# A change to a kernel

A Trainium2 kernel in Tile for eight cores. Each change is traced through the code before it is run; then its result is given, and at the end why.

## The inputs

From the reference program:

~~~python
kernel_name = 'mk_seq_preln_d2_jaxref_r8_9f8cfd'
~~~

The reference program's inputs, by name, type and shape, before any split over the cores:

~~~text
L0_attn_x: bfloat16 [4, 512, 256]
L0_attn_q_kernel: bfloat16 [16, 256, 128]
L0_attn_kv_kernel: bfloat16 [2, 8, 256, 128]
L0_attn_out_kernel: bfloat16 [16, 128, 256]
L0_attn_q_norm_scale: bfloat16 [128]
L0_attn_k_norm_scale: bfloat16 [128]
L0_ffn_gate_w: bfloat16 [16, 256]
L0_ffn_w1: bfloat16 [16, 352, 256]
L0_ffn_w2: bfloat16 [16, 256, 176]
L0_ffn_shared_w1: bfloat16 [704, 256]
L0_ffn_shared_w2: bfloat16 [256, 352]
L1_attn_Wq: bfloat16 [256, 256]
L1_attn_Wk: bfloat16 [256, 256]
L1_attn_Wv: bfloat16 [256, 256]
L1_attn_Wo: bfloat16 [256, 256]
L1_attn_bo: bfloat16 [256]
L1_ffn_w1: bfloat16 [1024, 256]
L1_ffn_b1: bfloat16 [1024]
L1_ffn_w2: bfloat16 [256, 1024]
L1_ffn_b2: bfloat16 [256]
~~~

## The kernel

This version passes the check below. Parts that the changes do not touch are left out, as marked.

~~~python
import math
import ml_dtypes
import numpy as np
from concourse import bass, mybir
from concourse.libnrt import get_dma_mask_from_physical, logical_to_physical_core_id
BF, F16, F32, I32 = mybir.dt.bfloat16, mybir.dt.float16, mybir.dt.float32, mybir.dt.int32
ACT = mybir.ActivationFunctionType
ALU = mybir.AluOpType
AX = mybir.AxisListType
POOL = mybir.EngineType.Pool
ALL = [list(range(8))]
CORES = ("core_a", "core_b", "hbm")
ATTN_SCALE = 0.08838834764831845
SET_EXP, SET_LN_EXP, SET_GELU, SET_SILU = 0, 6, 10, 18
SUM_LO, SUM_HI = 1e-30, 1e30
def input_shard_spec():
    return {
        "L0_attn_x": (("core_a", "core_b"), None, None),
        "L0_attn_q_kernel": ("hbm", None, None),
        "L0_attn_kv_kernel": (None, "hbm", None, None),
        "L0_attn_out_kernel": ("hbm", None, None),
        "L0_ffn_w1": (CORES, None, None),
        "L0_ffn_w2": (CORES, None, None),
        "L1_ffn_w1": (CORES, None),
        "L1_ffn_w2": (None, CORES),
    }
def _const_tables():
    bf = ml_dtypes.bfloat16
    ident = np.eye(128, dtype=np.float32)
    blk = np.kron(np.eye(2), np.full((64, 64), 1.0 / 128.0)).astype(np.float32)
    p = np.arange(128)[:, None]
    c = np.arange(128)[None, :]
    masks = np.concatenate([(p <= c), (p > c)], axis=1).astype(np.float32)
    negm = np.where(masks > 0, 0.0, -1e30).astype(np.float32)
    frac = np.arange(0, 128, 2, dtype=np.float32) / 128
    ts = np.float32(10000.0) ** frac
    ang = (np.arange(512, dtype=np.float32)[None, :] / ts[:, None]).astype(np.float32)
    cos = np.concatenate([np.cos(ang)] * 2, axis=0)
    sin = np.concatenate([np.sin(ang)] * 2, axis=0)
    big = np.concatenate([ident, blk, masks, negm, negm], axis=1).astype(bf)
    big16 = np.concatenate([ident, cos, sin], axis=1).astype(np.float16)
    flat = np.full((8, 3, 128), 16, np.int64)
    for r in range(8):
        f = np.arange(352)
        flat[r].reshape(-1)[:352] = 2 * r + f // 176
    sel = np.zeros((17, 25, 128), np.float32)
    for k, row in enumerate(flat.reshape(24, 128)):
        sel[row, k, np.arange(128)] = 1.0
    sel[16, 24, :] = 1.0
    return big, big16, sel.reshape(17, 25 * 128).astype(bf)
def _peer(arm, rank):
    phys = logical_to_physical_core_id(arm.logical - arm.logical % 8 + rank)
    return dict(
        pid=phys % 8,
        routing_id=arm.pa.rid,
        dma_engine_mask=get_dma_mask_from_physical(arm.pa.phys, phys),
    )
def kernel(tc, ins, outs):
    nc = tc.nc
    ins = {k: v[:] for k, v in ins.items()}
    V, S, G, P, SY = nc.vector, nc.scalar, nc.gpsimd, nc.tensor, nc.sync
    with tc.high_priority():
        pid = nc.sync.partition_id()
        vhalf = nc.vector.partition_id() % 2
    half = pid % 2
    big_np, big16_np, sel_np = _const_tables()
    big_d = nc.inline_tensor(big_np, name="ktab")
    big16_d = nc.inline_tensor(big16_np, name="ktab16")
    sel_d = nc.inline_tensor(sel_np, name="ksel")
    import contextlib
    with contextlib.ExitStack() as st:
        cp = st.enter_context(tc.sbuf_pool(name="consts", bufs=1))
        def T(shape, dt, name):
            return cp.tile(shape, dt, name=name)
        sp = st.enter_context(tc.sbuf_pool(name="small", bufs=4))
        p0cm = tc.sbuf_pool(name="l0", bufs=1)
        l0p = p0cm.__enter__()
        def T0(shape, dt, name):
            return l0p.tile(shape, dt, name=name)
        def act_table(set_id):
            ld = mybir.InstLoadActFuncSet(name=nc.get_next_instruction_name(), act_func_set_id=set_id, ins=[], outs=[])
            return tc.keep_in_program_order(S.add_instruction(ld))
        act_table(SET_LN_EXP)
        xin = T0([128, 4, 256], BF, "xin")
        xd = ins["L0_attn_x"].rearrange("b t d -> (b t) d")
# ... lines 86 to 95 left out
        SY.dma_start(out=big16[:], in_=big16_d[:, :])
        ident16, cosT, sinT = big16[:, 0:128], big16[:, 128:640], big16[:, 640:1152]
        big = T([128, 1024], BF, "big")
        S.dma_start(out=big[:], in_=big_d[:, :])
        ident, blk, masks = big[:, 0:128], big[:, 128:256], big[:, 256:512]
        negm2 = big[:, 512:1024].rearrange("p (a b) -> p a b", a=2)
        wq = T0([128, 8, 2, 128], BF, "wq")
# ... lines 103 to 111 left out
        sw1 = ins["L0_ffn_shared_w1"].rearrange("(g i) h -> i g h", g=2)
        SY.dma_start(out=nat1[96:128, :, 2, :], in_=sw1[bass.ds(pid * 32, 32)])
        nat2 = T0([128, 2, 384], BF, "nat2")
        for e in range(2):
# ... lines 116 to 119 left out
        sw2 = ins["L0_ffn_shared_w2"].rearrange("(k p) i -> p k i", p=128)
        SY.dma_start(out=nat2[:, :, 352:384], in_=sw2[:, :, bass.ds(pid * 32, 32)])
        f1n = T0([128, 256], BF, "f1n")
        SY.dma_start(out=f1n[:], in_=ins["L1_ffn_w1"])
# ... lines 124 to 131 left out
        wo = T0([128, 8, 256], BF, "wo")
        SY.dma_start(out=wo[:], in_=ins["L0_attn_out_kernel"].rearrange("n h d -> h n d"))
        xown = T([128, 2, 256], BF, "xown")
        SY.dma_start(out=xown[:], in_=xd[bass.ds(half * 256, 256)].rearrange("(t p) d -> p t d", p=128))
        l1w = T([128, 4, 2, 256], BF, "l1w")
        for i, nm in enumerate(("L1_attn_Wq", "L1_attn_Wk", "L1_attn_Wv")):
            SY.dma_start(out=l1w[:, i], in_=ins[nm].rearrange("(p k) c -> p k c", k=2))
        SY.dma_start(out=l1w[:, 3], in_=ins["L1_attn_Wo"].rearrange("(k p) c -> p k c", p=128))
        sel = T([128, 25 * 128], BF, "sel")
        brow = T([128, 1024], BF, "brow")
        ones1 = T([128, 256], BF, "ones1")
        G.memset(ones1[:], 1.0)
        econst = T([128, 2, 16], F32, "econst")
        G.memset(econst[:], math.e)
        onesf = T([128, 128], F32, "onesf")
        G.memset(onesf[:], 1.0)
        epst = T([128, 4], F32, "epst")
        G.memset(epst[:, 0:1], 1e-5)
        G.memset(epst[:, 1:2], 1e-6)
        G.memset(epst[:, 2:3], math.log(ATTN_SCALE))
        gqf = T0([128, 2, 3], F32, "gqf")
        tabs = T0([128, 2, 4, 512], F16, "tabs")
        wpad = T([128, 2, 2, 16, 32], BF, "wpad")
        G.memset(wpad[:], 0.0)
        G.memset(brow[:], 0.0)
        G.memset(sel[:], 0.0)
        SY.dma_start(out=sel[0:17, :], in_=sel_d[:, :])
        SY.dma_start(out=brow[0:1, :], in_=ins["L1_ffn_b1"].unsqueeze(0))
        bob2 = T([128, 2, 256], BF, "bob2")
        SY.dma_start(out=bob2[:, 0, :], in_=ins["L1_attn_bo"].unsqueeze(0).to_broadcast([128, 256]))
        SY.dma_start(out=bob2[:, 1, :], in_=ins["L1_ffn_b2"].unsqueeze(0).to_broadcast([128, 256]))
        va = T([128, 4, 4, 129], F16, "va")
        G.memset(va[:, :, :, 128:129], 1.0)
        every = T([128, 8, 2822], BF, "every")
        slot = T0([128, 2822], BF, "slot")
        wc = T([128, 2, 2, 96], BF, "wc")
        w2c = T([128, 256], BF, "w2c")
        gT = T([128, 2, 16], BF, "gT")
        xnT = T0([128, 2, 512], F16, "xnT")
        qT = T0([128, 4, 2, 512], F16, "qT")
# ... lines 172 to 174 left out
        PT = T0([128, 4, 4, 2, 256], BF, "PT")
        enc = T0([128, 4, 8, 128], F16, "enc")
        rca = T([128, 32], F32, "rca")
        prec = T([128, 2, 256], F16, "prec")
        x1 = T([128, 2, 256], F32, "x1")
        x2 = T([128, 2, 256], F32, "x2")
        xlT = T([128, 2, 256], F16, "xlT")
        xpT = T([128, 2, 256], F16, "xpT")
        def layer_norm(src, ntile, dst, psum, tag, dstT, step=1):
            dT = dstT.rearrange("p k (t c) -> p k t c", c=128)
            for t0 in range(0, ntile, step):
                mv = sp.tile([128, step, 2], F32, name="mv", tag=f"mv{step}")
                for t in range(step):
                    bs = sp.tile([128, 6], F32, name="bs")
                    V.bn_stats(bs[:], src[:, t0 + t, :])
                    V.bn_aggr(mv[:, t, :], bs[:])
                rs = sp.tile([128, step], F32, name="rs", tag=f"rs{step}")
                S.activation(rs[:], mv[:, :, 1], ACT.Ln, bias=epst[:, 0:1])
                S.activation(rs[:], rs[:], ACT.Exp, scale=-0.5)
                for t in range(step):
                    V.tensor_scalar(dst[:, t0 + t, :], src[:, t0 + t, :], mv[:, t, 0:1], rs[:, t : t + 1], op0=ALU.subtract, op1=ALU.mult)
                pt = psum.tile([128, 2, step, 128], F16, name="lnT", tag=tag[(t0 // step) % len(tag)])
                for t in range(step):
                    for k in range(2):
                        P.transpose(pt[:, k, t, :], dst[:, t0 + t, k::2], ident16)
                V.tensor_copy(dT[:, :, t0 : t0 + step, :], pt[:])
        def unsafe_flag(rcp, n, psum, tag, bufs=1):
            ok = sp.tile([128, n], F32, name="ok", tag=f"ok{n}")
            V.tensor_scalar(ok[:], rcp, SUM_HI, None, op0=ALU.is_le)
            cnt = sp.tile([128, 1], F32, name="cnt")
            V.scalar_tensor_tensor(ok[:], rcp, SUM_LO, ok[:], op0=ALU.is_ge, op1=ALU.mult)
            V.tensor_reduce(cnt[:], ok[:], axis=AX.X, op=ALU.add)
            ps = psum.tile([1, 1], F32, name="flg", tag=tag, bufs=bufs)
            P.matmul(ps[:], lhsT=cnt[:], rhs=onesf[:, 0:1], start=True, stop=True)
            fl = sp.tile([1, 1], I32, name="fl")
            V.tensor_scalar(fl[:], ps[:], 128.0 * n - 0.5, None, op0=ALU.is_lt)
            return nc.values_load(fl[:], min_val=0, max_val=1)
        with tc.psum_pool(name="ps0", bufs=1, reuse_waits="tile") as ps0, tc.sbuf_pool(name="w0", bufs=2, reuse_waits="tile") as wp:
            def pt(shape, dt, tag, bufs=1):
                return ps0.tile(shape, dt, name=tag, tag=tag, bufs=bufs)
            xn = T0([128, 4, 256], F16, "xn")
            mv = T0([128, 4, 2], F32, "mv0")
            rs = T0([128, 4], F32, "rs0")
            wkr = T0([128, 2, 2, 2, 2, 64], BF, "wkr")
            wqr = T0([128, 4, 2, 2, 2, 64], BF, "wqr")
# ... lines 220 to 222 left out
            def first(key, shape, dt, bufs):
                if key not in tl:
                    tl[key] = wp.tile(shape, dt, name=key[0], bufs=bufs)
                return tl[key]
            def TB(e, i, c):
                col = (0, 1, 0, 2)[c]
                src = sinT if c >= 2 else cosT
                sc_ = gqf[:, i, (0, 1, 0, 2)[c] : (0, 1, 0, 2)[c] + 1]
                if e is S:
                    S.activation(tabs[:, i, c, :], src, ACT.Copy, scale=sc_)
                else:
                    e.tensor_scalar(tabs[:, i, c, :], src, sc_, None, op0=ALU.mult)
            def AR(e, n):
                for s in range(2):
                    if n < 2:
                        V.tensor_copy(wkr[:, n, s], wk[:, 2 * n : 2 * n + 2, :, 64 * s : 64 * s + 64].rearrange("p i k c -> p k i c"))
                    else:
                        n0 = 4 * ((n - 2) // 2) + n % 2
                        V.tensor_copy(wqr[:, n - 2, s], wq[:, n0 : n0 + 3 : 2, :, 64 * s : 64 * s + 64].rearrange("p i k c -> p k i c"))
            def PJ(e, n, s):
                w = wkr[:, n] if n < 2 else wqr[:, n - 2]
                if s == 0:
                    tl["pj", n] = pt([128, 2, 512], F32, "sc", 2)
                for k in range(2):
                    P.matmul(tl["pj", n][:, s, :], lhsT=w[:, s, k].rearrange("p i c -> p (i c)"), rhs=xnT[:, k, :], start=k == 0, stop=k == 1)
            def CP(e, n, s):
                S.copy(first(("qs", n), [128, 2, 512], F16, 4)[:, s, :], tl["pj", n][:, s, :])
            def SQ(e, n, s):
                qs, sq = tl["qs", n][:, s, :], first(("sq", n), [128, 2, 512], BF, 5)[:, s, :]
                if e is S:
                    S.activation(sq, qs, ACT.Square)
                else:
                    e.tensor_tensor(sq, qs, qs, op=ALU.mult)
            def rot(n):
                return (1, kT[:, n]) if n < 2 else (0, qT[:, n - 2])
            def RU(e, n):
                gi, dst = rot(n)
                V.tensor_tensor(dst, tl["qs", n][:], tabs[:, gi, 0:2, :], op=ALU.mult)
            def RW(e, n):
                gi, dst = rot(n)
                for s in range(2):
                    V.tensor_tensor(first(("w", n), [128, 2, 512], F16, 4)[:, 1 - s, :], tl["qs", n][:, s, :], tabs[:, gi, 2 + s, :], op=ALU.mult)
            def RA(e, n):
                gi, dst = rot(n)
                V.tensor_tensor(dst, dst, tl["w", n][:], op=ALU.add)
            def SSK(e, n):
                tl["ssk", n] = pt([128, 8], F32, "a", 4)
                for j in range(4):
                    for s in range(2):
                        P.matmul(tl["ssk", n][:, 2 * j : 2 * j + 2], lhsT=tl["sq", n][:, s, 128 * j : 128 * j + 128], rhs=blk[:, 0::64], start=s == 0, stop=s == 1)
            def RK(e, n):
                r = rk[:, 8 * n : 8 * n + 8]
                S.activation(r, tl["ssk", n][:], ACT.Ln, bias=epst[:, 1:2])
                S.activation(r, r, ACT.Exp, scale=-0.5, bias=epst[:, 2:3])
            def SS(e, n):
                tl["ss", n] = pt([128, 512], F32, "a", 4)
                for s in range(2):
                    P.matmul(tl["ss", n][:], lhsT=blk, rhs=tl["sq", n][:, s, :], start=s == 0, stop=s == 1)
            def LN(e, n):
                S.activation(tl["ss", n][:], tl["ss", n][:], ACT.Ln, bias=epst[:, 1:2])
            def EX(e, n):
                tl["r", n] = wp.tile([128, 512], F16, name="r", bufs=2)
                S.activation(tl["r", n][:], tl["ss", n][:], ACT.Exp, scale=-0.5)
            def QS(e, n):
                dst = qT[:, n - 2]
                V.tensor_tensor(dst, dst, tl["r", n][:].unsqueeze(1).to_broadcast([128, 2, 512]), op=ALU.mult)
            def VP(e, j):
                tl["v", j] = pt([128, 512], F32, "a", 4)
                for k in range(2):
                    P.matmul(tl["v", j][:], lhsT=xnT[:, k, 128 * j : 128 * j + 128], rhs=wv[:, :, k, :], start=k == 0, stop=k == 1)
            def VC(e, j):
                S.copy(va[:, j, :, 0:128], tl["v", j][:].rearrange("p (g h) -> p g h", g=4))
# ... lines 295 to 303 left out
            def WT(e, b):
                tl["wt", b] = pt([128, 8, 128], BF, "a", 4)
                for i, blck in enumerate(blocks[8 * b : 8 * b + 8]):
                    P.transpose(tl["wt", b][:, i, :], blck, ident)
            def WC(e, b):
                n = len(blocks[8 * b : 8 * b + 8])
                S.copy(slot[:, b * 1024 : b * 1024 + n * 128], tl["wt", b][:, 0:n, :].rearrange("p a b -> p (a b)"))
            def LW(e):
                tl["lw"] = tp = pt([128, 8, 128], BF, "a", 4)
                for g in range(2):
                    for k in range(2):
                        P.transpose(tp[:, g * 2 + k, 0:96], natc[0:96, g, k::2], ident[0:96, 0:96])
                for hh in range(2):
                    P.transpose(tp[0:96, 4 + hh, :], natc2[:, hh, :], ident)
                for k in range(2):
                    P.transpose(tp[:, 6 + k, 0:16], gwn[:, k::2], ident[0:16, 0:16])
            def LC(e):
                tp = tl["lw"]
                V.tensor_copy(wc[:].rearrange("p g k c -> p (g k) c"), tp[:, 0:4, 0:96])
                V.tensor_copy(w2c[0:96, :], tp[0:96, 4:6, :].rearrange("p a b -> p (a b)"))
                V.tensor_copy(gT[:], tp[:, 6:8, 0:16])
            def WS(e, c):
                if c == 0:
                    V.tensor_reduce(fa[:, 0:1], f1n[:], axis=AX.X, op=ALU.add, apply_absolute_value=True)
                    V.tensor_reduce(fa[:, 1:2], f2n[:], axis=AX.XY, op=ALU.add, apply_absolute_value=True)
                    return
                for c in range(3):
                    term = slot[:, 2816 + 2 * c : 2818 + 2 * c]
                    e.tensor_copy(term, fa[:])
                    if c < 2:
                        e.tensor_tensor(fa[:], fa[:], term, op=ALU.subtract)
            def BC(e):
                with tc.collective(replica_groups=ALL, shared_outs=[every[:]], sems=1) as cc:
                    (recv,) = cc.sems
                    inc = cc.remote_dma_broadcast_einops(every[:], slot[:], remote_sem=recv, repeat="R p f -> S p R f")
                    cc.wait_inc(recv, inc, acquire=[every[:]])
            def SC(e, kp, j):
                nq = 256 if j < 3 else 128
                tl["sc", kp, j] = sc = pt([128, 2, 2, 256], F32, "sc", 2)
                for h in range(2):
                    for s in range(2):
                        for i in range(2):
                            b = slice(64 * i, 64 * i + 64)
                            P.matmul(sc[:, i, h, 0:nq], lhsT=kT[b, kp, s, 128 * j : 128 * j + 128], rhs=qT[b, 2 * kp + h, s, 128 * j : 128 * j + nq], start=s == 0, stop=s == 1)
            def XP(e, kp, j, i):
                nq = 256 if j < 3 else 128
                S.activation(PT[:, 2 * kp + i, j, :, 0:nq], tl["sc", kp, j][:, i, :, 0:nq], ACT.Exp, scale=rk[:, kp * 8 + j * 2 + i : kp * 8 + j * 2 + i + 1])
            def MK(e, kp, j, i):
                nq = 256 if j < 3 else 128
                pt_ = PT[:, 2 * kp + i, j, :, 0:nq]
                e.tensor_tensor(pt_, pt_, masks[:, 0:nq].unsqueeze(1).to_broadcast([128, 2, nq]), op=ALU.mult)
            def PV(e, kp, t, i):
                g = 2 * kp + i
                js = [j for j in (t - 1, t) if j >= 0]
                tl["o", t, g] = o = pt([128, 2, 129], F32, "a", 4)
                for h in range(2):
                    for j in js:
                        P.matmul(o[:, h, :], lhsT=PT[:, g, j, h, (t - j) * 128 : (t - j) * 128 + 128], rhs=va[:, j, g, :], start=j == js[0], stop=j == js[-1])
            def RC(e, kp, t, i):
                g = 2 * kp + i
                V.reciprocal(rca[:, t * 8 + 2 * g : t * 8 + 2 * g + 2], tl["o", t, g][:, :, 128])
            def EN(e, kp, t, i):
                g = 2 * kp + i
                rc = rca[:, t * 8 + 2 * g : t * 8 + 2 * g + 2]
                V.tensor_tensor(enc[:, t, 2 * g : 2 * g + 2, :], tl["o", t, g][:, :, 0:128], rc.unsqueeze(2).to_broadcast([128, 2, 128]), op=ALU.mult)
            def ET(e, a, t):
                tl["et", a, t] = pt([128, 4, 128], F16, "a", 4)
                for n in range(4):
                    P.transpose(tl["et", a, t][:, n, :], enc[:, t, 4 * a + n, :], ident16)
            def EC(e, a, t):
                (S.copy if e is S else V.tensor_copy)(enc[:, t, 4 * a : 4 * a + 4], tl["et", a, t][:])
            def OP(e, a, t):
                if a == 0:
                    ops = tl["op", t] = pt([128, 256], F32, "a", 4)
                    ops = ops[:]
                else:
                    if t == 0:
                        tl["ops"] = pt([128, 4, 256], F32, "sc", 2)
                    ops = tl["ops"][:, t, :]
                for n in range(4 * a, 4 * a + 4):
                    P.matmul(ops, lhsT=enc[:, t, n, :], rhs=wo[:, n, :], start=n == 4 * a, stop=n == 4 * a + 3)
            def OC(e, t):
                (S.copy if e is S else V.tensor_copy)(partA[:, t, :], tl["op", t][:])
            def X0(e):
                V.tensor_tensor(x1[:], partA[:, bass.ds(vhalf * 2, 2), :], xown[:], op=ALU.add)
            def FL(e, c):
                if c == 0:
                    ok = sp.tile([128, 32], F32, name="ok")
                    V.tensor_scalar(ok[:], rca[:], SUM_HI, None, op0=ALU.is_le)
                    tl["cnt"] = sp.tile([128, 1], F32, name="cnt")
                    V.scalar_tensor_tensor(ok[:], rca[:], SUM_LO, ok[:], op0=ALU.is_ge, op1=ALU.mult)
                    V.tensor_reduce(tl["cnt"][:], ok[:], axis=AX.X, op=ALU.add)
                elif c == 1:
                    tl["fl"] = pt([1, 1], F32, "a", 4)
                    P.matmul(tl["fl"][:], lhsT=tl["cnt"][:], rhs=onesf[:, 0:1], start=True, stop=True)
                else:
                    tl["flag"] = sp.tile([1, 1], I32, name="fl")
                    V.tensor_scalar(tl["flag"][:], tl["fl"][:], 128.0 * 32 - 0.5, None, op0=ALU.is_lt)
            def SD(e):
                V.tensor_tensor(send[:], partA[:, bass.ds((1 - vhalf) * 2, 2), :], tl["ops"][:, bass.ds((1 - vhalf) * 2, 2), :], op=ALU.add)
            fns = dict(TB=TB, AR=AR, PJ=PJ, CP=CP, SQ=SQ, RU=RU, RW=RW, RA=RA, SSK=SSK, RK=RK, SS=SS, LN=LN, EX=EX, QS=QS, VP=VP, VC=VC, WT=WT)
            fns.update(WC=WC, LW=LW, LC=LC, WS=WS, BC=BC, SC=SC, XP=XP, MK=MK, PV=PV, RC=RC, EN=EN, ET=ET, EC=EC, OP=OP, OC=OC, X0=X0, FL=FL, SD=SD)
# ... lines 406 to 431 left out
            with tc.manual_schedule(engines={mybir.EngineType.PE, mybir.EngineType.Activation, mybir.EngineType.DVE}):
                def stats(t):
                    bs = sp.tile([128, 6], F32, name="bs")
                    V.bn_stats(bs[:], xin[:, t, :])
                    return bs
                def rsqrt(t):
                    S.activation(rs[:, t : t + 2], mv[:, t : t + 2, 1], ACT.Ln, bias=epst[:, 0:1])
                    S.activation(rs[:, t : t + 2], rs[:, t : t + 2], ACT.Exp, scale=-0.5)
                def apply(t):
                    V.tensor_scalar(xn[:, t, :], xin[:, t, :], mv[:, t, 0:1], rs[:, t : t + 1], op0=ALU.subtract, op1=ALU.mult)
                def turn(t0):
                    ps = pt([128, 2, 2, 128], F16, "a", 4)
                    for t in range(2):
                        for k in range(2):
                            P.transpose(ps[:, k, t, :], xn[:, t0 + t, k::2], ident16)
                    return ps
                warm = pt([128, 2, 512], F32, "sc", 2)
                def keep_warm(n):
                    for i in range(n):
                        P.matmul(warm[:, 0, 0:256], lhsT=ones1[:, 0:128], rhs=ones1[:], start=True, stop=True)
                keep_warm(14)
                b = [stats(0), stats(1)]
                V.bn_aggr(mv[:, 0, :], b[0][:])
                V.bn_aggr(mv[:, 1, :], b[1][:])
                rsqrt(0)
                b += [stats(2), stats(3)]
                V.bn_aggr(mv[:, 2, :], b[2][:])
                V.bn_aggr(mv[:, 3, :], b[3][:])
                rsqrt(2)
                apply(0)
                apply(1)
                for hb in range(2):
                    V.tensor_copy(gqf[64 * hb : 64 * hb + 64, :, 0:2], gq[:])
                xt = xnT[:].rearrange("p k (t c) -> p k t c", c=128)
                tr0 = turn(0)
                apply(2)
                apply(3)
                V.tensor_scalar(gqf[:, :, 2], gqf[:, :, 1], -1.0, None, op0=ALU.mult)
                keep_warm(2)
                tr2 = turn(2)
                V.tensor_copy(xt[:, :, 0:2, :], tr0[:])
                AR(V, first_pair)
                V.tensor_copy(xt[:, :, 2:4, :], tr2[:])
                keep_warm(2)
                engine = dict(S=S, V=V, G=G, P=P)
                for task in order:
                    name, eng = task.split(":")
                    name, *arg = name.split(",")
                    if name != "AR" or int(arg[0]) != first_pair:
                        fns[name](engine[eng], *map(int, arg))
                flag = nc.values_load(tl["flag"][:], min_val=0, max_val=1)
                V.tensor_tensor(x1[:], x1[:], tl["ops"][:, bass.ds(vhalf * 2, 2), :], op=ALU.add)
            with tc.If(flag != 0):
                identf = T0([128, 128], F32, "identf")
                V.tensor_copy(identf[:], ident)
                kf = kT[:].rearrange("p g s t -> p (g s t)")
                qf = qT[:].rearrange("p n s t -> p (n s t)")
                vf = va[:].rearrange("p j g h -> p j (g h)")
                ef = enc[:].rearrange("p t n h -> p t (n h)")
                with tc.For_i(0, 2, 1) as kp:
                    kk = xn[:].rearrange("p t d -> p (t d)").rearrange("p (s t) -> p s t", s=2)
                    V.tensor_copy(kk.rearrange("p s t -> p (s t)"), kf[:, bass.ds(kp * 1024, 1024)])
                    with tc.For_i(0, 2, 1) as h:
                        qq = xin[:].bitcast(F16).rearrange("p t d -> p (t d)").rearrange("p (s t) -> p s t", s=2)
                        V.tensor_copy(qq.rearrange("p s t -> p (s t)"), qf[:, bass.ds(kp * 2048 + h * 1024, 1024)])
                        for i in range(2):
                            b = slice(64 * i, 64 * i + 64)
                            for t in range(4):
                                js = [j for j in (t - 1, t) if j >= 0]
                                n_ = len(js)
                                sm = wp.tile([128, 2, 128], F32, name="sm", bufs=1)
                                for c, j in enumerate(js):
                                    m0 = (t - j) * 128
                                    sc = pt([128, 128], F32, "a", 4)
                                    for s in range(2):
                                        P.matmul(sc[:], lhsT=kk[b, s, 128 * j : 128 * j + 128], rhs=qq[b, s, 128 * t : 128 * t + 128], start=s == 0, stop=s == 1)
                                    ssb = wp.tile([128, 128], F32, name="ssb", bufs=1)
                                    V.scalar_tensor_tensor(ssb[:], sc[:], rk[:, bass.ds(kp * 8 + (j * 2 + i), 1)], masks[:, m0 : m0 + 128], op0=ALU.mult, op1=ALU.mult)
                                    V.tensor_tensor(ssb[:], ssb[:], negm2[:, 0, m0 : m0 + 128], op=ALU.add)
                                    st_ = pt([128, 128], F32, "a", 4)
                                    P.transpose(st_[:], ssb[:], identf[:])
                                    V.tensor_copy(sm[:, c, :], st_[:])
                                mx = sp.tile([128, 1], F32, name="mx")
                                V.tensor_reduce(mx[:], sm[:, 0:n_, :], axis=AX.XY, op=ALU.max, negate=True)
                                pb = wp.tile([128, 2, 128], BF, name="pb", bufs=1)
                                S.activation(pb[:, 0:n_, :], sm[:, 0:n_, :], ACT.Exp, bias=mx[:])
                                o = pt([128, 129], F32, "sc", 2)
                                for c, j in enumerate(js):
                                    st_ = pt([128, 128], BF, "a", 4)
                                    P.transpose(st_[:], pb[:, c, :], ident)
                                    pj = wp.tile([128, 128], BF, name="pj", bufs=1)
                                    V.tensor_copy(pj[:], st_[:])
                                    P.matmul(o[:], lhsT=pj[:], rhs=vf[:, j, bass.ds(kp * 258 + 129 * i, 129)], start=c == 0, stop=c == n_ - 1)
                                rr = sp.tile([128, 1], F32, name="rr")
                                V.reciprocal(rr[:], o[:, 128:129])
                                V.tensor_scalar(ef[:, t, bass.ds(kp * 512 + h * 128 + 256 * i, 128)], o[:, 0:128], rr[:], None, op0=ALU.mult)
                part = wq[:, 0:4].bitcast(F16).rearrange("p n k h -> p n (k h)")
                encs = wk[:].bitcast(F16).rearrange("p n k h -> p (n k) h")
                eff = enc[:].rearrange("p t n h -> p (t n h)")
                pf = part.rearrange("p t d -> p (t d)")
                with tc.For_i(0, 4, 1) as t:
                    et = pt([128, 8, 128], F16, "a", 4)
                    for n in range(8):
                        P.transpose(et[:, n, :], eff[:, bass.ds(t * 1024 + 128 * n, 128)], ident16)
                    V.tensor_copy(encs, et[:])
                    ops = pt([128, 256], F32, "a", 4)
                    for n in range(8):
                        P.matmul(ops[:], lhsT=encs[:, n, :], rhs=wo[:, n, :], start=n == 0, stop=n == 7)
                    V.tensor_copy(pf[:, bass.ds(t * 256, 256)], ops[:])
                po = part.rearrange("p t d -> p (t d)")
                V.tensor_copy(send[:].rearrange("p t d -> p (t d)"), po[:, bass.ds((1 - vhalf) * 512, 512)])
                V.tensor_tensor(x1[:], part[:, bass.ds(vhalf * 2, 2), :], xown[:], op=ALU.add)
        for i in range(2):
            G.tensor_copy(wpad[:, i, :, :, 0:16], l1w[:, i].rearrange("p k (n c) -> p k n c", c=16))
        def pair_exchange(dst, src_of, stream):
            with tc.collective(replica_groups=ALL, shared_outs=[dst[:]], sems=1, stream=stream) as cc:
                (recv,) = cc.sems
                for arm in tc.SwitchCoreId(n=128, engines=[POOL]):
                    rank = arm.logical % 8
                    to = _peer(arm, rank ^ 1)
                    cc.remote_dma(dst[:], src_of(rank), remote_sem=recv, **to)
                    cc.wait_inc(recv, bin(to["dma_engine_mask"]).count("1"), acquire=[dst[:]])
        pair_exchange(prec, lambda rank: send[:], "x0")
        p0cm.__exit__(None, None, None)
        with tc.psum_pool(name="ps1", bufs=1, reuse_waits="tile") as ps1, tc.sbuf_pool(name="w1", bufs=3, reuse_waits="tile") as wp:
            def pt(shape, dt, tag, bufs=1):
                return ps1.tile(shape, dt, name=tag, tag=tag, bufs=bufs)
            xm = T([128, 2, 256], F16, "xm")
            xmT = T([128, 2, 256], F16, "xmT")
            for t in range(2):
                V.tensor_tensor(x1[:, t, :], x1[:, t, :], prec[:, t, :], op=ALU.add)
            layer_norm(x1, 2, xm, ps1, ("misc", "y0"), xmT[:])
            act_table(SET_SILU)
            lg = pt([128, 2, 16], F32, "misc")
            for t in range(2):
                for k in range(2):
                    P.matmul(lg[:, t, :], lhsT=xmT[:, k, 128 * t : 128 * t + 128], rhs=gT[:, k, :], start=k == 0, stop=k == 1)
            comb = T([128, 2, 17], BF, "comb")
            G.memset(comb[:, :, 16:17], 1.0)
            combT = T([128, 256], BF, "combT")
            G.memset(combT[:], 0.0)
            lgs = T([128, 2, 16], F32, "lgs")
            V.tensor_copy(lgs[:], lg[:])
            m8 = T([128, 2, 8], F32, "m8")
            ex = T([128, 2, 16], F32, "ex")
            sm = T([128, 2], F32, "esum")
            for t in range(2):
                V.max(m8[:, t, :], lgs[:, t, :])
            V.tensor_tensor(ex[:], lgs[:], m8[:, :, 0:1].to_broadcast([128, 2, 16]), op=ALU.subtract)
            G.tensor_tensor(ex[:], econst[:], ex[:], op=ALU.pow)
            V.tensor_reduce(sm[:], ex[:], axis=AX.X, op=ALU.add)
            V.reciprocal(sm[:], sm[:])
            for t in range(2):
                V.scalar_tensor_tensor(ex[:, t, :], lgs[:, t, :], m8[:, t, 5:6], ex[:, t, :], op0=ALU.is_ge, op1=ALU.mult)
                V.tensor_scalar(comb[:, t, 0:16], ex[:, t, :], sm[:, t : t + 1], None, op0=ALU.mult)
                ct = pt([17, 128], BF, "misc")
                P.transpose(ct[:], comb[:, t, :], ident)
                V.tensor_copy(combT[0:17, 128 * t : 128 * t + 128], ct[:])
            y = [pt([128, 256], F32, f"y{t}") for t in range(2)]
            for i in range(25):
                r, j = divmod(i, 3)
                n = 128 if i < 24 else 96
                gu = pt([128, 2, 256], F32, "gu", 3)
                for g in range(2):
                    for k in range(2):
                        if i < 24:
                            c0 = ((j * 2 + g) * 2 + k) * 128
                            w = every[:, r, c0 : c0 + 128]
                        else:
                            w = wc[:, g, k, :]
                        P.matmul(gu[0:n, g, :], lhsT=w, rhs=xmT[:, k, :], start=k == 0, stop=k == 1)
                cb = pt([128, 256], F32, "cb", 2)
                P.matmul(cb[0:n], lhsT=sel[:, 128 * i : 128 * i + n], rhs=combT[:], start=True, stop=True)
                sg = wp.tile([128, 256], BF, name="sg")
                S.activation(sg[0:n], gu[0:n, 0, :], ACT.Silu)
                hh = wp.tile([128, 256], BF, name="hh")
                V.tensor_tensor(hh[0:n], gu[0:n, 1, :], sg[0:n], op=ALU.mult)
                ac = wp.tile([128, 256], BF, name="ac")
                V.tensor_tensor(ac[0:n], cb[0:n], hh[0:n], op=ALU.mult)
                w2 = every[:, r, 1536 + 256 * j : 1792 + 256 * j] if i < 24 else w2c[0:96, :]
                for t in range(2):
                    P.matmul(y[t][:], lhsT=ac[0:n, 128 * t : 128 * t + 128], rhs=w2, start=i == 0, stop=i == 24)
            act_table(SET_LN_EXP)
            for t in range(2):
                V.tensor_tensor(x2[:, t, :], x1[:, t, :], y[t][:], op=ALU.add)
        p2 = st.enter_context(tc.sbuf_pool(name="l1", bufs=1, reuse_waits="tile"))
        def T2(shape, dt, name):
            return p2.tile(shape, dt, name=name)
        x3 = T2([128, 2, 256], F32, "x3")
        x2b = T2([128, 2, 256], F32, "x2b")
        x3b = T2([128, 2, 256], F32, "x3b")
        v1a = T2([128, 4, 16, 17], F16, "v1a")
        G.memset(v1a[:, :, :, 16:17], 1.0)
        fq = T2([128, 2, 8, 256], BF, "fq")
        gath = T2([128, 8, 2, 256], BF, "gath")
        G.memset(gath[:], 0.0)
        fneg = T2([128, 2, 8, 256], BF, "fneg")
        thr = T([128, 2, 2], F32, "thr")
        with tc.psum_pool(name="ps2", bufs=1, reuse_waits="tile") as ps2, tc.sbuf_pool(name="w2", bufs=3, reuse_waits="tile") as wp:
            def pt(shape, dt, tag, bufs=1):
                return ps2.tile(shape, dt, name=tag, tag=tag, bufs=bufs)
            xl = T([128, 2, 256], F16, "xl")
            with tc.high_priority():
                layer_norm(x2, 2, xl, ps2, ("o0", "o1"), xlT[:])
            pair_exchange(xpT, lambda rank: xlT[:], "x1")
            q1T = T2([128, 4, 256], F16, "q1T")
            k1T = T2([128, 4, 512], F16, "k1T")
            npj = [0]
            def pj_bank():
                npj[0] += 1
                return pt([128, 2, 256], F32, f"o{npj[0] % 2}")
            def project(i, h, src, dst, copy):
                ps = pj_bank()
                for a in range(2):
                    for k in range(2):
                        P.matmul(ps[:, a, :], lhsT=wpad[:, i, k, 8 * h + 4 * a : 8 * h + 4 * a + 4, :], rhs=src[:, k, :], start=k == 0, stop=k == 1)
                return copy(dst[:, 2 * h : 2 * h + 2, :], ps[:])
            def values(s, src):
                ps = pj_bank()
                for t in range(2):
                    for k in range(2):
                        P.matmul(ps[:, t, :], lhsT=src[:, k, 128 * t : 128 * t + 128], rhs=l1w[:, 2, k, :], start=k == 0, stop=k == 1)
                V.tensor_copy(v1a[:, 2 * s : 2 * s + 2, :, 0:16], ps[:].rearrange("p t (n c) -> p t n c", c=16))
# ... lines 655 to 659 left out
            def probs(hp, c):
                hg, i0 = divmod(2 * hp, 4)
                sc = pt([128, 2, 2, 256], F32, "sc", 3)
                for jj in range(2):
                    for a in range(2):
                        b0 = 32 * (i0 + a)
                        jt = 2 * c + jj
                        P.matmul(sc[:, a, jj, :], lhsT=k1T[b0 : b0 + 32, hg, 128 * jt : 128 * jt + 128], rhs=q1T[b0 : b0 + 32, hg, :], start=True, stop=True)
                pe = wp.tile([128, 2, 2, 256], BF, name="pe", bufs=8)
                S.activation(pe[:], sc[:], ACT.Exp, scale=0.25)
                pts[hp, c] = pe
            def weighted(hp):
                for a in range(2):
                    n = 2 * hp + a
                    for t in range(2):
                        for jt in range(4):
                            P.matmul(ob[t][:, n, :], lhsT=pts[hp, jt // 2][:, a, jt % 2, 128 * t : 128 * t + 128], rhs=v1a[:, jt, n, :], start=jt == 0, stop=jt == 3)
            AHEAD = 4
# ... lines 678 to 686 left out
            project(1, 1, xpT, k1T[:, :, 256:512], V.tensor_copy)
            ob = [None, None]
            for t in range(2):
                ob[t] = pt([128, 16, 17], F32, f"o{t}")
            for hp in range(8):
# ... lines 692 to 695 left out
                if hp == 0:
                    fsum = sp.tile([128, 2], F32, name="fsum")
                    V.tensor_reduce(fsum[:], every[:, :, 2816:2822].rearrange("p r (c i) -> p i r c", i=2), axis=AX.XY, op=ALU.add)
                    fs = pt([128, 4, 256], F32, "sc", 3)
                    P.matmul(fs[:, 0, 0:2], lhsT=onesf[:], rhs=fsum[:], start=True, stop=True)
                    V.tensor_scalar(thr[:, :, 0], fs[:, 0, 0:2], 1.0 / 262144.0, 1e-8, op0=ALU.mult, op1=ALU.max)
                    V.tensor_scalar(thr[:, :, 1], thr[:, :, 0], -0.5, None, op0=ALU.mult)
                    V.tensor_scalar(thr[:, :, 0], thr[:, :, 0], 0.5, None, op0=ALU.mult)
                    for i in range(2):
                        src = every[:, :, 2304 + 256 * i : 2560 + 256 * i]
                        V.tensor_scalar(fneg[:, i], src, thr[:, i, 1:2], None, op0=ALU.is_lt)
                        V.tensor_scalar(fq[:, i], src, thr[:, i, 0:1], None, op0=ALU.is_gt)
                        V.tensor_tensor(fq[:, i], fq[:, i], fneg[:, i], op=ALU.subtract)
                    for t in range(2):
                        V.tensor_tensor(x2b[:, t, :], x2[:, t, :], bob2[:, 0, :], op=ALU.add)
            o1T = T2([128, 2, 2, 128], F16, "o1T")
            xf = T2([128, 2, 256], F16, "xf")
# ... lines 713 to 715 left out
            def normalise():
                for t in range(2):
                    V.reciprocal(rc1[:, t, :], ob[t][:, :, 16])
                    V.tensor_tensor(o1[:, t], ob[t][:, :, 0:16], rc1[:, t, :].unsqueeze(2).to_broadcast([128, 16, 16]), op=ALU.mult)
            def finish(t):
                tp = pt([128, 2, 128], F16, f"o{t}")
                for k in range(2):
                    P.transpose(tp[:, k, :], o1[:, t].rearrange("p n c -> p (n c)")[:, 128 * k : 128 * k + 128], ident16)
                V.tensor_copy(o1T[:, :, t, :], tp[:])
                ps = pt([128, 256], F32, f"o{t}")
                for k in range(2):
                    P.matmul(ps[:], lhsT=o1T[:, k, t, :], rhs=l1w[:, 3, k, :], start=k == 0, stop=k == 1)
                V.tensor_tensor(x3[:, t, :], x2b[:, t, :], ps[:], op=ALU.add)
                layer_norm(x3[:, t : t + 1, :], 1, xf[:, t : t + 1, :], ps2, (f"o{t}",), xfT[:, :, 128 * t : 128 * t + 128])
                G.tensor_tensor(x3b[:, t, :], x3[:, t, :], bob2[:, 1, :], op=ALU.add)
# ... lines 731 to 743 left out
            def tail():
                for t in range(2):
                    finish(t)
                for t in range(2):
                    ffn(t)
# ... lines 749 to 751 left out
            with tc.If(flag1 != 0):
# ... lines 753 to 756 left out
                with tc.For_i(0, 4, 1) as hg:
                    qk = wp.tile([128, 768], F16, name="qk", bufs=1)
                    V.tensor_copy(qk[:, 0:256], qf[:, bass.ds(hg * 256, 256)])
                    V.tensor_copy(qk[:, 256:768], kf[:, bass.ds(hg * 512, 512)])
                    for i in range(4):
                        for t in range(2):
# ... lines 763 to 765 left out
                            mx = sp.tile([128, 1], F32, name="mx")
                            V.tensor_reduce(mx[:], sf, axis=AX.X, op=ALU.max)
                            V.tensor_scalar(mx[:], mx[:], -0.25, None, op0=ALU.mult)
                            pb = wp.tile([128, 512], BF, name="pb1", bufs=1)
# ... lines 770 to 773 left out
                            pj = wp.tile([128, 4, 128], BF, name="pj1", bufs=1)
# ... lines 775 to 778 left out
                            rr = sp.tile([128, 1], F32, name="rr")
# ... lines 780 to 797 left out
        S.dma_start(out=od[:, 0], in_=outb[:])
        SY.dma_start(out=od[:, 1:8], in_=gath[:, 1:8])
~~~

## The check

Each version is built for the chip and then run in the instruction-level simulator with its race detector on. The run must end, and the outputs must be finite and agree with the reference within bounds. A version can fail by a data race, a semaphore race, a deadlock, NaN or inf, wrong values, a read of memory that it has not written, or a refusal by the build. The simulator fills memory that was never written with NaN and refuses most reads of bytes that still belong to an earlier tile. Tile gives a tile its slot at its first write; tiles of one tag take their slots in the order in which the code first writes them, while other ready work may be reordered; a deadlock over slots is found when the kernel is built.

## Change 1, to the kernel above

~~~diff
--- before.py
+++ after.py
@@ -59,9 +59,7 @@
     nc = tc.nc
     ins = {k: v[:] for k, v in ins.items()}
     V, S, G, P, SY = nc.vector, nc.scalar, nc.gpsimd, nc.tensor, nc.sync
-    with tc.high_priority():
-        pid = nc.sync.partition_id()
-        vhalf = nc.vector.partition_id() % 2
+    pid = nc.sync.partition_id()
     half = pid % 2
     big_np, big16_np, sel_np = _const_tables()
     big_d = nc.inline_tensor(big_np, name="ktab")
@@ -141,8 +139,6 @@
         brow = T([128, 1024], BF, "brow")
         ones1 = T([128, 256], BF, "ones1")
         G.memset(ones1[:], 1.0)
-        econst = T([128, 2, 16], F32, "econst")
-        G.memset(econst[:], math.e)
         onesf = T([128, 128], F32, "onesf")
         G.memset(onesf[:], 1.0)
         epst = T([128, 4], F32, "epst")
@@ -445,6 +441,7 @@
                         for k in range(2):
                             P.transpose(ps[:, k, t, :], xn[:, t0 + t, k::2], ident16)
                     return ps
+                vhalf = V.partition_id() % 2
                 warm = pt([128, 2, 512], F32, "sc", 2)
                 def keep_warm(n):
                     for i in range(n):
@@ -480,7 +477,7 @@
                     if name != "AR" or int(arg[0]) != first_pair:
                         fns[name](engine[eng], *map(int, arg))
                 flag = nc.values_load(tl["flag"][:], min_val=0, max_val=1)
-                V.tensor_tensor(x1[:], x1[:], tl["ops"][:, bass.ds(vhalf * 2, 2), :], op=ALU.add)
+                ops4 = tl["ops"]
             with tc.If(flag != 0):
                 identf = T0([128, 128], F32, "identf")
                 V.tensor_copy(identf[:], ident)
@@ -515,7 +512,7 @@
                                 V.tensor_reduce(mx[:], sm[:, 0:n_, :], axis=AX.XY, op=ALU.max, negate=True)
                                 pb = wp.tile([128, 2, 128], BF, name="pb", bufs=1)
                                 S.activation(pb[:, 0:n_, :], sm[:, 0:n_, :], ACT.Exp, bias=mx[:])
-                                o = pt([128, 129], F32, "sc", 2)
+                                o = pt([128, 129], F32, "a", 4)
                                 for c, j in enumerate(js):
                                     st_ = pt([128, 128], BF, "a", 4)
                                     P.transpose(st_[:], pb[:, c, :], ident)
@@ -541,6 +538,8 @@
                 po = part.rearrange("p t d -> p (t d)")
                 V.tensor_copy(send[:].rearrange("p t d -> p (t d)"), po[:, bass.ds((1 - vhalf) * 512, 512)])
                 V.tensor_tensor(x1[:], part[:, bass.ds(vhalf * 2, 2), :], xown[:], op=ALU.add)
+                V.memset(ops4[:], 0.0)
+            V.tensor_tensor(x1[:], x1[:], ops4[:, bass.ds(vhalf * 2, 2), :], op=ALU.add)
         for i in range(2):
             G.tensor_copy(wpad[:, i, :, :, 0:16], l1w[:, i].rearrange("p k (n c) -> p k n c", c=16))
         def pair_exchange(dst, src_of, stream):
@@ -558,39 +557,21 @@
                 return ps1.tile(shape, dt, name=tag, tag=tag, bufs=bufs)
             xm = T([128, 2, 256], F16, "xm")
             xmT = T([128, 2, 256], F16, "xmT")
-            for t in range(2):
-                V.tensor_tensor(x1[:, t, :], x1[:, t, :], prec[:, t, :], op=ALU.add)
-            layer_norm(x1, 2, xm, ps1, ("misc", "y0"), xmT[:])
-            act_table(SET_SILU)
-            lg = pt([128, 2, 16], F32, "misc")
-            for t in range(2):
-                for k in range(2):
-                    P.matmul(lg[:, t, :], lhsT=xmT[:, k, 128 * t : 128 * t + 128], rhs=gT[:, k, :], start=k == 0, stop=k == 1)
             comb = T([128, 2, 17], BF, "comb")
             G.memset(comb[:, :, 16:17], 1.0)
             combT = T([128, 256], BF, "combT")
             G.memset(combT[:], 0.0)
             lgs = T([128, 2, 16], F32, "lgs")
-            V.tensor_copy(lgs[:], lg[:])
             m8 = T([128, 2, 8], F32, "m8")
             ex = T([128, 2, 16], F32, "ex")
+            th = T([128, 2, 16], F32, "th")
             sm = T([128, 2], F32, "esum")
-            for t in range(2):
-                V.max(m8[:, t, :], lgs[:, t, :])
-            V.tensor_tensor(ex[:], lgs[:], m8[:, :, 0:1].to_broadcast([128, 2, 16]), op=ALU.subtract)
-            G.tensor_tensor(ex[:], econst[:], ex[:], op=ALU.pow)
-            V.tensor_reduce(sm[:], ex[:], axis=AX.X, op=ALU.add)
-            V.reciprocal(sm[:], sm[:])
-            for t in range(2):
-                V.scalar_tensor_tensor(ex[:, t, :], lgs[:, t, :], m8[:, t, 5:6], ex[:, t, :], op0=ALU.is_ge, op1=ALU.mult)
-                V.tensor_scalar(comb[:, t, 0:16], ex[:, t, :], sm[:, t : t + 1], None, op0=ALU.mult)
-                ct = pt([17, 128], BF, "misc")
-                P.transpose(ct[:], comb[:, t, :], ident)
-                V.tensor_copy(combT[0:17, 128 * t : 128 * t + 128], ct[:])
-            y = [pt([128, 256], F32, f"y{t}") for t in range(2)]
-            for i in range(25):
+            held = {}
+            def block(i):
+                return 128 if i < 24 else 96
+            def gate_up(i):
                 r, j = divmod(i, 3)
-                n = 128 if i < 24 else 96
+                n = block(i)
                 gu = pt([128, 2, 256], F32, "gu", 3)
                 for g in range(2):
                     for k in range(2):
@@ -600,20 +581,97 @@
                         else:
                             w = wc[:, g, k, :]
                         P.matmul(gu[0:n, g, :], lhsT=w, rhs=xmT[:, k, :], start=k == 0, stop=k == 1)
+                sg = wp.tile([128, 256], BF, name="sg")
+                S.activation(sg[0:n], gu[0:n, 0, :], ACT.Silu)
+                return gu, sg
+            def hidden(i, gu, sg):
+                n = block(i)
+                held[i] = wp.tile([128, 256], BF, name="hh", bufs=7)
+                V.tensor_tensor(held[i][0:n], gu[0:n, 1, :], sg[0:n], op=ALU.mult)
+            def down(i):
+                r, j = divmod(i, 3)
+                n = block(i)
                 cb = pt([128, 256], F32, "cb", 2)
                 P.matmul(cb[0:n], lhsT=sel[:, 128 * i : 128 * i + n], rhs=combT[:], start=True, stop=True)
-                sg = wp.tile([128, 256], BF, name="sg")
-                S.activation(sg[0:n], gu[0:n, 0, :], ACT.Silu)
-                hh = wp.tile([128, 256], BF, name="hh")
-                V.tensor_tensor(hh[0:n], gu[0:n, 1, :], sg[0:n], op=ALU.mult)
                 ac = wp.tile([128, 256], BF, name="ac")
-                V.tensor_tensor(ac[0:n], cb[0:n], hh[0:n], op=ALU.mult)
+                V.tensor_tensor(ac[0:n], cb[0:n], held[i][0:n], op=ALU.mult)
+                return ac
+            def add_out(i, ac):
+                r, j = divmod(i, 3)
+                n = block(i)
                 w2 = every[:, r, 1536 + 256 * j : 1792 + 256 * j] if i < 24 else w2c[0:96, :]
                 for t in range(2):
                     P.matmul(y[t][:], lhsT=ac[0:n, 128 * t : 128 * t + 128], rhs=w2, start=i == 0, stop=i == 24)
-            act_table(SET_LN_EXP)
-            for t in range(2):
-                V.tensor_tensor(x2[:, t, :], x1[:, t, :], y[t][:], op=ALU.add)
+            with tc.manual_schedule(engines={mybir.EngineType.PE, mybir.EngineType.Activation, mybir.EngineType.DVE}):
+                mv = T([128, 2, 2], F32, "mvm")
+                rs = T([128, 2], F32, "rsm")
+                V.tensor_tensor(x1[:, 0, :], x1[:, 0, :], prec[:, 0, :], op=ALU.add)
+                G.tensor_tensor(x1[:, 1, :], x1[:, 1, :], prec[:, 1, :], op=ALU.add)
+                for t in range(2):
+                    bs = sp.tile([128, 6], F32, name="bs")
+                    V.bn_stats(bs[:], x1[:, t, :])
+                    V.bn_aggr(mv[:, t, :], bs[:])
+                    S.activation(rs[:, t : t + 1], mv[:, t, 1:2], ACT.Ln, bias=epst[:, 0:1])
+                    S.activation(rs[:, t : t + 1], rs[:, t : t + 1], ACT.Exp, scale=-0.5)
+                act_table(SET_SILU)
+                for t in range(2):
+                    V.tensor_scalar(xm[:, t, :], x1[:, t, :], mv[:, t, 0:1], rs[:, t : t + 1], op0=ALU.subtract, op1=ALU.mult)
+                y = []
+                for t in range(2):
+                    xt = pt([128, 2, 128], F16, f"y{t}")
+                    for k in range(2):
+                        P.transpose(xt[:, k, :], xm[:, t, k::2], ident16)
+                    V.tensor_copy(xmT[:, :, 128 * t : 128 * t + 128], xt[:])
+                lg = pt([128, 2, 16], F32, "misc")
+                for t in range(2):
+                    for k in range(2):
+                        P.matmul(lg[:, t, :], lhsT=xmT[:, k, 128 * t : 128 * t + 128], rhs=gT[:, k, :], start=k == 0, stop=k == 1)
+                V.tensor_copy(lgs[:], lg[:])
+                for t in range(2):
+                    V.max(m8[:, t, :], lgs[:, t, :])
+                V.tensor_tensor(th[:], lgs[:], m8[:, :, 0:1].to_broadcast([128, 2, 16]), op=ALU.subtract)
+                S.activation(th[:], th[:], ACT.Tanh, scale=0.5)
+                first = [gate_up(0), gate_up(1)]
+                V.tensor_scalar(ex[:], th[:], -1.0, 1.0, op0=ALU.mult, op1=ALU.add)
+                V.reciprocal(ex[:], ex[:])
+                V.scalar_tensor_tensor(ex[:], th[:], 1.0, ex[:], op0=ALU.add, op1=ALU.mult)
+                hidden(0, *first[0])
+                V.tensor_reduce(sm[:], ex[:], axis=AX.X, op=ALU.add)
+                for t in range(2):
+                    V.scalar_tensor_tensor(ex[:, t, :], lgs[:, t, :], m8[:, t, 5:6], ex[:, t, :], op0=ALU.is_ge, op1=ALU.mult)
+                V.reciprocal(sm[:], sm[:])
+                hidden(1, *first[1])
+                for t in range(2):
+                    V.tensor_scalar(comb[:, t, 0:16], ex[:, t, :], sm[:, t : t + 1], None, op0=ALU.mult)
+                hidden(2, *gate_up(2))
+                ct = pt([17, 2, 128], BF, "misc")
+                for t in range(2):
+                    P.transpose(ct[:, t, :], comb[:, t, :], ident)
+                V.tensor_copy(combT[0:17, :], ct[:].rearrange("p t c -> p (t c)"))
+                hidden(3, *gate_up(3))
+                y = [pt([128, 256], F32, f"y{t}") for t in range(2)]
+                done = 0
+                queue = []
+                for i in range(4, 25):
+                    gu = gate_up(i)
+                    n = 1 if i < 8 or i - done < 3 else 2
+                    queue.append((done, down(done)))
+                    done += 1
+                    hidden(i, *gu)
+                    if n == 2:
+                        queue.append((done, down(done)))
+                        done += 1
+                    while len(queue) > 1:
+                        add_out(*queue.pop(0))
+                while done < 25:
+                    queue.append((done, down(done)))
+                    done += 1
+                    add_out(*queue.pop(0))
+                while queue:
+                    add_out(*queue.pop(0))
+                act_table(SET_LN_EXP)
+                for t in range(2):
+                    V.tensor_tensor(x2[:, t, :], x1[:, t, :], y[t][:], op=ALU.add)
         p2 = st.enter_context(tc.sbuf_pool(name="l1", bufs=1, reuse_waits="tile"))
         def T2(shape, dt, name):
             return p2.tile(shape, dt, name=name)
~~~

### Trace

1. Hunks in order.
 - `pid` leaves `high_priority`. `vhalf` moves to `V.partition_id() % 2` inside the first `manual_schedule`.
 - `econst` is removed.
 - The add of `tl["ops"]` into `x1` moves past the `If`, under the name `ops4` (PSUM tag "sc", 2 slots).
 - In the `If`, `o` moves from "sc" to "a" (4 slots), and `ops4` is set to 0 at the end.
 - The MoE stage is rewritten under `manual_schedule`: a hand-written layer norm (`mvm`, `rsm`), a softmax through Tanh (`th`), and 25 blocks split into `gate_up`, `hidden`, `down`, `add_out`. Tag `hh` grows to 7 slots. `xt` takes the tags y0/y1, and `ct` becomes [17,2,128].

2. Is `vhalf` set before every use? The users are `X0`, `SD`, the `If` body and the moved add. `X0` and `SD` are closures called from the `order` loop, which follows `vhalf = V.partition_id() % 2`. The value is made on the vector engine, and all four users are vector instructions. `pid` is still made on sync, and only sync DMAs index with it. The priority change moves time only.

3. `econst` had one printed reader, the removed `G.tensor_tensor(... op=ALU.pow)`. No printed line reads it now.

4. Does the `If` still give the right `x1`? Flag 0: `x1 = partA + xown` from `X0`, then `+ ops4`, the same sum as before. Flag set: `V.tensor_tensor(x1[:], part..., xown[:])` overwrites, `V.memset(ops4[:], 0.0)` follows, and the later add contributes 0. `SD` reads `tl["ops"]` in the schedule, ahead of the memset; both are vector work on one tracked tile. The memset writes F32 to PSUM, which the Trainium skill allows VectorE (4-byte dtypes).

5. Does holding `ops4` through the `If` starve a tag? "sc" tiles are [128,2,2,256] F32 = 4 KiB, 2 banks; two slots take 4 banks. "a" takes 4 banks, 8 in all. `o` was the only "sc" user in the body, and it now asks for "a". [128,129] F32 is 516 bytes, inside a 2 KiB slot.

6. The "a" slots in the body, first trip t=0, js=[0]: `sc`, `st_`, then the BF `st_`, then `o`, each in a slot. `sc` frees at the `scalar_tensor_tensor`, `st_` at its copy. At t=1 there are two `sc`/`st_` pairs, then `st_`, `o`, and `st_` again while `o` lives. At most `o` plus one or two others are live, of 4. `o` ends at `V.tensor_scalar(ef...)`, before the next t. Tiles entering from the schedule ("op", "et", "fl") have their readers `OC`, `EC`, `FL` there. No cycle forms.

7. The new layer norm. V adds x1[:,0], and G adds x1[:,1] from F32 and F16, both in SBUF, so the no-PSUM rule for GpSimd holds. `V.bn_stats(bs[:], x1[:, 1, :])` reads what G writes, and Tile orders it through its semaphores. `mv` and `rs` are written per t before S and V read them. All four Ln/Exp precede `act_table(SET_SILU)`. x1 is then read for `xm`, and is unchanged until `x2`.

8. Rebound Python names include `mv`, `rs`, `first`, `xt`, `y`. The closures that used the old `first` ran in the first schedule. `add_out` looks up `y` when called, after `y = [pt([128, 256], ...)]`. `wp` and `pt` are the ps1/w1 versions throughout.

9. PSUM in ps1: gu 3, cb 2, y0, y1, misc: 8 banks. y0/y1 hold `xt` first, freed by `V.tensor_copy(xmT...)`, then the accumulators. misc holds `lg`, freed by the copy to `lgs`, then `ct`. `ct[:, 1, :]` starts 256 bytes in, with even unit-step runs, so the transpose's paired 2-byte writes land at their own addresses.

10. Is Tanh softmax equal to exp? With z = l − max ≤ 0 and h = tanh(z/2), exp(z) = (1+h)/(1−h). The code forms `ex = -h + 1`, its reciprocal, then `(h + 1) * ex`. 1−h lies in [1,2], so no division by zero; the maximum gives h = 0 and 1, so `sm` ≥ 1. For very negative z the absolute error is near 1e-7. The reduce comes before the top-6 mask, as before.

11. Is Tanh available while the SILU set is active? The Trainium skill names Tanh in the exp and sigmoid sets and does not list the silu set. It says that a back-end pass normally puts a load before each activation needing one. The printed lines show no mismatch; this remains an unclosed doubt.

12. Engine orders at the head. PE: xt transposes, lg, gate_up 0, 1, 2, ct transposes, gate_up 3. S: Tanh, Silu 0, 1, 2, 3. V: th, ex, hidden 0, reduce, mask, hidden 1, comb, hidden 2, combT copy, hidden 3. ct waits on comb, which V issues before hidden 2. gate_up(3) reuses gu slot 0, freed by hidden 0. Every wait points at work emitted earlier, so program order cannot deadlock. G's memsets of `comb` column 16 and of `combT` are tracked ahead of the transposes and copy.

13. The loop.
 - i=4: gate_up 4 (slot of gu 1, freed), down 0, hidden 4, queue [0].
 - i=5: down 1, hidden 5, add_out 0.
 - i=7: done becomes 4, queue [3].
 - i=8: i−done = 4, n=2: down 4, hidden 8, down 5; add_out 3 and 4.
 - i=9: i−done = 3, n=2: down 6, hidden 9, down 7; add_out 5 and 6.
 - i=10: 10−8 = 2, n=1, and so on to the end.
 - i=24: down 22, done 23, hidden 24, add_out 21.
 - Tail: down 23, add_out 22; down 24, add_out 23; add_out 24.
 Each block is added once and in order 0..24, so `start=i == 0` and `stop=i == 24` bracket the accumulation.

14. Slots: at most five `hh` live against 7. `ac` peaks at 3: at i=8 ac 3, 4, 5, where ac 5 takes ac 2's slot, released by add_out 2 at i=7; at i=9 ac 7 takes ac 4's, released at i=8. cb for block k waits on `ac` of k−2, emitted earlier. `sg` i is read by hidden i, so 3 slots suffice.

15. Operands: `hidden` and `down` each take one PSUM and one SBUF input, and all start at partition 0. Block 24 uses n=96 in every read and write. `hh` grows by 4×512 = 2 KiB in w1, which opens after `l0` is closed; `th` replaces `econst` byte for byte.

16. The ffn code in the partly omitted lines is untouched.

17. Forecast: no fault was found. The riskiest access is `ops4` read after the `If`; the move of `o` to `pt([128, 129], F32, "a", 4)` and the memset close it. The Tanh table set is the remaining doubt. The version should pass.

Verdict before the run: it passes the check (chance of passing: 84 in 100).

### Result

The version passed the check.

## Why change 1 passed

A near version deadlocked:

~~~text
concourse.bass_interp.DeadlockException: Deadlock detected!
Tile sc_863 (needed by I-823, BassTileLoopBlock from kernel.py::488) is waiting for a slot of tag 'sc' (without tag= or offset=, a tile's tag is its name) of pool 'ps0' (bufs=2); only 1 of that tag's slots is held (by sc_662), but this control-flow block can't start until as many are free as its body uses.
If the tiles on a line above must be live at the same time, raise bufs= for their tag or give some of them another tag.
Core 0, ins I-1117, BassTileLoopBlock from kernel.py::529 deadlocked waiting for instruction I-982, InstTensorScalarPtr from kernel.py::524 to complete in instruction I-1117
[cut]
~~~

From that version to this one:

~~~diff
--- before.py
+++ after.py
@@ -513,5 +513,5 @@
                                 pb = wp.tile([128, 2, 128], BF, name="pb", bufs=1)
                                 S.activation(pb[:, 0:n_, :], sm[:, 0:n_, :], ACT.Exp, bias=mx[:])
-                                o = pt([128, 129], F32, "sc", 2)
+                                o = pt([128, 129], F32, "a", 4)
                                 for c, j in enumerate(js):
                                     st_ = pt([128, 128], BF, "a", 4)
~~~

The easiest place to break was the moved read of `tl["ops"]`. Before the change, the add into `x1` stood inside the schedule, so that "sc" tile was finished with ahead of `with tc.If(flag != 0):`. Now `V.memset(ops4[:], 0.0)` at the end of the `If` and the add after it keep one of the two "sc" slots occupied through the whole recovery body.

The rule comes from the message: a control-flow block "can't start until as many are free as its body uses". The near version kept `o = pt([128, 129], F32, "sc", 2)` inside the loops. Its run reports that the loop block waits for a slot of 'sc' with `bufs=2` while `sc_662` holds one. That tile is `ops4`: its last uses lie behind the loop, so it still holds a slot there, and the message counts only one slot as held. The body writes eight `o` tiles for each `h`, and the one free slot is not enough for it, so the loop needs `ops4` released and its release needs the loop.

In this version `o = pt([128, 129], F32, "a", 4)` removes the only "sc" request from the body, and the held slot blocks nothing. The "a" tiles that come from the schedule have their readers there, and inside the body at most `o` and a few short-lived tiles overlap, against four slots. For the taken branch the memset makes the later add contribute zero. Whether the run took that branch is not shown.

The trace in hindsight. The forecast was right. Step 5 decided it: it saw `ops4` held through the `If` and `o` now asking for "a". Step 6 then counted the live "a" tiles, but without the message's rule that a block needs its slots free before it starts. The recount agrees: "sc" 2 × 4 KiB plus four "a" banks make 8; blocks 0 to 24 are added once each, in order; `ac` peaks at 3 of 3; `hh` adds 2 KiB. The pass settles the slots and the Tanh softmax values within the check. Step 11's doubt about the Tanh table set on a chip stays open.

To carry over. When a PSUM tile's last read moves past a control-flow block, check whether the block's body asks for slots of the same tag; the block cannot start until enough of them are free for its body.
